# A change to a kernel

A Trainium2 kernel in raw Bass. Each change is traced through the code before it is run; then its result is given, and at the end why.

## The inputs

From the reference program:

~~~python
kernel_name = 'mk_adj_preln_d4_adj_r2_05f67f'
~~~

The reference program's inputs, by name, type and shape:

~~~text
x: float32 [32, 256, 128]
adj: float32 [32, 256, 256]
L0_gnn_W_t: float32 [128, 128]
L0_gnn_b_t: float32 [128]
L0_gnn_W_h: float32 [128, 128]
L0_gnn_theta: float32 [128, 128]
L1_gnn_gamma: float32 [128]
L1_gnn_beta: float32 [128]
L1_gnn_W_self: float32 [128, 128]
L1_gnn_W_neigh: float32 [128, 128]
L2_gnn_epsilon: float32 []
L2_gnn_W1: float32 [128, 512]
L2_gnn_b1: float32 [512]
L2_gnn_rms_weight: float32 [512]
L2_gnn_W2: float32 [512, 128]
L2_gnn_b2: float32 [128]
L3_gnn_fc_w: float32 [128, 1024]
L3_gnn_fc_b: float32 [1024]
L3_gnn_q_w: float32 [128, 1]
L3_gnn_q_b: float32 [1]
L3_gnn_k_w: float32 [128, 1]
L3_gnn_k_b: float32 [1]
L3_gnn_fp_w: float32 [1024, 128]
L3_gnn_fp_b: float32 [128]
~~~

## The kernel

This version passes the check below. Parts that the changes do not touch are left out, as marked.

~~~python
import concourse.bass as bass
from concourse import mybir
from contextlib import ExitStack
class Signal:
    def __init__(self, semaphore, per_pair):
        self.semaphore = semaphore
        self.per_pair = per_pair
    def at(self, pair, k=None):
        return pair * self.per_pair + (self.per_pair if k is None else k)
def due(count):
    return not isinstance(count, int) or count > 0
def four_layer_gnn_kernel(nc, x, adj, theta, w_h, w_t, b_t, gamma, beta, w_self, w_neigh, epsilon,
# ... lines 13 to 17 left out
    ACT = mybir.ActivationFunctionType
    B, N, D = x.shape
    P = 128
    HALVES = N // P
    R = 2 * HALVES
    PAIRS = B // 2
    HID = w1.shape[1]
    HB = HID // P
    HEADS = fc_w.shape[1] // D
    GROUPS = 2 * HEADS // 2
    GPG = GROUPS // 2
    QROWS = 96
# ... lines 30 to 36 stand in the diff
    x_v = x.rearrange("b n d -> (b n) d").rearrange("(t r p) d -> t p r d", r=R, p=P)
    out_v = out.rearrange("b n d -> (b n) d").rearrange("(b r p) d -> b p r d", r=HALVES, p=P)
    ctx = ExitStack()
    with ctx:
        def sb(name, shape, dt=fp32):
            return ctx.enter_context(nc.sbuf_tensor(name, shape, dt))
        def sem(name):
            return ctx.enter_context(nc.semaphore(name))
        def signal(name, per_pair=1):
            return Signal(sem(name), per_pair)
        ident = sb("ident", [P, P])
        ones = sb("ones", [P, P])
# ... lines 49 to 52 left out
        w2_sb = sb("w2_sb", [P, HB, D])
        b1_sb = sb("b1_sb", [P, HB])
        rmsw_sb = sb("rmsw_sb", [P, HB])
        gamma_sb = sb("gamma_sb", [P, 1])
        beta_sb = sb("beta_sb", [P, 1])
        w_head = sb("w_head", [P, HEADS * D])
        w_qk = sb("w_qk", [P, 3, 32])
        b_qk = sb("b_qk", [QROWS, 1])
        select = sb("select", [QROWS, 2 + 2 * HEADS])
        bt_rows = sb("bt_rows", [P, D])
        b2_rows = sb("b2_rows", [P, D])
        bfin_rows = sb("bfin_rows", [P, D])
        eps_col = sb("eps_col", [P, 1])
        bias_row = sb("bias_row", [1, 3 * D + 1])
        qkw_sb = sb("qkw_sb", [P, 2])
        qkb_sb = sb("qkb_sb", [1, 2])
# ... lines 69 to 78 stand in the diff
        x_in = sb("x_in", [P, R, D])
        X = [sb(f"X{i}", [P, R, D]) for i in range(2)]
        XH = [sb(f"XH{i}", [P, R, D]) for i in range(2)]
        ZH = [sb(f"ZH{i}", [P, R, D]) for i in range(2)]
        G = [sb(f"G{i}", [P, R, HEADS, D]) for i in range(2)]
        q_rows = [sb(f"q_rows{i}", [QROWS, 2 * N], bf16) for i in range(2)]
        k_rows = [sb(f"k_rows{i}", [QROWS, HEADS, 2 * N], bf16) for i in range(2)]
        st_e = sb("st_e", [P, R, 6])
        mv_e = sb("mv_e", [P, R, 2])
        lv_e = sb("lv_e", [P, R])
        rs_e = sb("rs_e", [P, R])
        xn_e = sb("xn_e", [P, R, D])
        h1_e = sb("h1_e", [P, R, D])
        ht_e = sb("ht_e", [P, R * P])
        y_e = sb("y_e", [P, R, D])
        het = sb("het", [P, R, D])
        gate = sb("gate", [P, R, D])
        mix = sb("mix", [P, R, D])
        elu = sb("elu", [P, R, D])
# ... lines 98 to 110 left out
        xn_l = sb("xn_l", [P, R, D])
        h2 = sb("h2", [P, R, D])
        zt = sb("zt", [P, R * P])
        hid = sb("hid", [P, HB, R * P])
        sq = sb("sq", [P, HB, R * P])
        rms_b = sb("rms_b", [P, R * P])
        x_b2 = sb("x_b2", [P, R, D])
        ht_l = sb("ht_l", [P, R * P])
        qk_f = sb("qk_f", [QROWS, 2 * N])
        qk_r = sb("qk_r", [QROWS, 2 * N])
        qk_s = sb("qk_s", [QROWS, 2 * N], bf16)
        S = [sb(f"S{i}", [P, 2, HALVES, N]) for i in range(SB)]
# ... lines 123 to 128 left out
        zf = [sb(f"zf{i}", [P, HALVES, D]) for i in range(2)]
        res = [sb(f"res{i}", [P, HALVES, D]) for i in range(2)]
        fc_sb = hid[:, 0:2, :].rearrange("p a n -> p (a n)")
        fct = hid[:, 2:4, :].rearrange("p a n -> p (a n)")
        fp_sb = sq[:, 0:2, :].rearrange("p a n -> p (a n)").rearrange("p (h d) -> p h d", d=D)
        fcb_cols = sq[:, 2:4, :].rearrange("p a n -> p (a n)").rearrange("p (h d) -> p h d", d=D)
        ws_sb = xn_l[:, 0, :]
# ... lines 136 to 163 left out
        e_xn = signal("e_xn", 3)
        e_h1 = signal("e_h1")
# ... lines 166 to 168 left out
        e_proj = signal("e_proj", 4)
        e_clamped = signal("e_clamped")
        e_gate = signal("e_gate", 3)
        e_hop0 = signal("e_hop0")
        e_dif = signal("e_dif")
        e_gated = signal("e_gated")
        e_mix = signal("e_mix")
        e_min = signal("e_min")
# ... lines 177 to 185 left out
        e_sp = signal("e_sp", 3)
        e_part = signal("e_part")
        e_x1 = signal("e_x1")
# ... lines 189 to 193 left out
        l_xn = signal("l_xn", 2)
        l_h2 = signal("l_h2")
# ... lines 196 to 198 left out
        l_hid = signal("l_hid", 4)
        l_sq = signal("l_sq", 4)
        l_sum = signal("l_sum", 3)
        l_ss_ps = signal("l_ss_ps")
        l_rms = signal("l_rms", 2)
        l_g = signal("l_g", 4)
        l_cl = signal("l_cl", 4)
        l_sig = signal("l_sig", 6)
        l_act = signal("l_act", 4)
        l_w2_ps = signal("l_w2_ps")
        l_xb = signal("l_xb")
# ... lines 210 to 219 stand in the diff
        h_max = signal("h_max", 16)
        h_neg = signal("h_neg", 8)
        h_leaky = signal("h_leaky", 8)
        h_exp = signal("h_exp", 8)
        h_rc = signal("h_rc", 8)
        h_norm = signal("h_norm", 8)
        h_tr = signal("h_tr", 16)
        h_et = signal("h_et", 16)
        h_av = signal("h_av", 16)
        f_z = signal("f_z", 2)
        f_c = signal("f_c", 2)
# ... lines 231 to 244 left out
        def _(sp):
            for dst, src in (
                (w_proj[:, 0:D], theta), (w_proj[:, D:2 * D], w_h), (w_proj[:, 2 * D:3 * D], w_t),
                (ws_sb, w_self), (w_l1[:, D:2 * D], w_neigh), (w1_sb[:, :], w1),
                (w2_sb[:, :, :], w2.rearrange("(b p) d -> p b d", p=P)),
# ... lines 250 to 259 left out
                (select[:, :], row_select),
            ):
                sp.dma_start(dst, src).then_inc(p_load, 16)
            with nc.allow_non_contiguous_dma(reason="three short vectors, once"):
                sp.dma_start(b1_sb[:, :], b1.rearrange("(b p) -> p b", p=P)).then_inc(p_load, 16)
                sp.dma_start(rmsw_sb[:, :], rms_w.rearrange("(b p) -> p b", p=P)).then_inc(p_load, 16)
# ... lines 266 to 273 left out
            def body(t, p, known):
                if mine(known, 3):
                    store(t - 3, 1)
                if known is None or known + 1 < PAIRS:
                    if due(l_mask.at(t - 1)):
                        sp.wait_ge(l_mask.semaphore, l_mask.at(t - 1))
                    if due(e_sums.at(t - 1)):
# ... lines 281 to 290 left out
        def _(pool):
            pool.memset(ident[:, :], 0.0).then_inc(p_pool, 1)
            pool.memset(ones[:, :], 1.0).then_inc(p_pool, 1)
            pool.memset(fence_pool[:, :], 0.0).then_inc(p_pool, 1)
# ... lines 295 to 298 left out
            def residual_bias(tl, q):
                pool.wait_ge(e_x1.semaphore, e_x1.at(tl))
                if due(l_x2.at(tl - 1)):
                    pool.wait_ge(l_x2.semaphore, l_x2.at(tl - 1))
                pool.tensor_tensor(x_b2[:, 0, :], X[q][:, 0, :], b2_rows[:, :], ALU.add)
                for r in range(1, R):
                    last = pool.tensor_tensor(x_b2[:, r, :], X[q][:, r, :], b2_rows[:, :], ALU.add)
                last.then_inc(l_xb.semaphore, 1)
            carried = [0]
            def carrier():
                carried[0] += 1
                column = 4 + carried[0] % 28
                return fence_pool[:, column:column + 1], fence_pool[:, 0:1], fence_pool[:, 1:2]
            def residual0(t, p):
                pool.wait_ge(e_elu.semaphore, e_elu.at(t))
                pool.tensor_tensor(X[p][:, :, :], x_in[:, :, :], mix[:, :, :], ALU.add)\
                    .then_inc(e_x0.semaphore, 1)
            def residual1(t, p):
                pool.wait_ge(e_part.semaphore, e_part.at(t))
# ... lines 318 to 360 stand in the diff
                    .then_inc(l_mask.semaphore, 1)
            def sum_squares(t, n):
                a, b = ((0, 1), (2, 3), (0, 2))[n]
                if n < 2:
                    pool.wait_ge(l_sq.semaphore, l_sq.at(t, 2 * n + 2))
                else:
# ... lines 367 to 386 stand in the diff
                for k in range(4):
                    row = S[u % SB][:, k // 2, k % 2, :]
                    last = pool.tensor_scalar(row, row, rc[u % SB][:, k:k + 1], 1.0, ALU.mult, ALU.mult)
                last.then_inc(h_norm.semaphore, 1)
            def final_out(pair, g, q):
                pool.wait_ge(f_s.semaphore, f_s.at(pair, 3 * g + 3))
                if due(stored[g].at(pair - 1)):
                    pool.wait_ge(stored[g].semaphore, stored[g].at(pair - 1))
                pool.tensor_tensor(res[g][:, :, :], XH[q][:, HALVES * g:HALVES * g + HALVES, :], zf[g][:, :, :],
                                   ALU.add)\
                    .then_inc(f_res.semaphore, 1)
            def body(t, p, known):
# ... lines 399 to 405 stand in the diff
                if late:
# ... lines 407 to 434 stand in the diff
                    normalise(t - 2, 2)
                if late:
                    silu_block(t - 1, 2)
# ... lines 438 to 451 stand in the diff
            iterations(pool, body)
        @block.scalar
        def _(act):
            act.preload_act_table_set("natural_log_exp_and_others")
            act.wait_ge(p_weights, 5)
            def adj_evac(t, p, g):
                act.wait_ge(e_adj_tr.semaphore, e_adj_tr.at(t, g + 1))
                if g == 0:
                    if due(e_masked.at(t - 1)):
                        act.wait_ge(e_masked.semaphore, e_masked.at(t - 1))
                for m in range(HALVES):
# ... lines 463 to 487 left out
            def gate_sigmoid(t):
                flat = gate[:, :, :].rearrange("p r d -> p (r d)")
                act.wait_ge(e_clamped.semaphore, e_clamped.at(t))
                act.activation(flat, flat, ACT.Exp, scale=-1.0).then_inc(e_gate.semaphore, 1)
                act.wait_ge(e_gate.semaphore, e_gate.at(t, 1))
                act.activation(flat, flat, ACT.Ln, bias=1.0).then_inc(e_gate.semaphore, 1)
                act.wait_ge(e_gate.semaphore, e_gate.at(t, 2))
                act.activation(flat, flat, ACT.Exp, scale=-1.0).then_inc(e_gate.semaphore, 1)
            def elu_exp(t):
                flat = elu[:, :, :].rearrange("p r d -> p (r d)")
                act.wait_ge(e_min.semaphore, e_min.at(t))
                act.activation(flat, flat, ACT.Exp).then_inc(e_expm.semaphore, 1)
            def softplus(t):
                flat = softp[:, :, :].rearrange("p r d -> p (r d)")
                act.wait_ge(e_pre.semaphore, e_pre.at(t))
                act.activation(flat, pre[:, :, :].rearrange("p r d -> p (r d)"), ACT.Abs).then_inc(e_sp.semaphore, 1)
                act.wait_ge(e_sp.semaphore, e_sp.at(t, 1))
                act.activation(flat, flat, ACT.Exp, scale=-1.0).then_inc(e_sp.semaphore, 1)
                act.wait_ge(e_sp.semaphore, e_sp.at(t, 2))
                act.activation(flat, flat, ACT.Ln, bias=1.0).then_inc(e_sp.semaphore, 1)
# ... lines 508 to 510 left out
            def hid_evac(t, b):
                act.wait_ge(l_hid_ps.semaphore, l_hid_ps.at(t, b + 1))
                act.activation(hid[:, b, :], ps_l[:, :], ACT.Identity, bias=b1_sb[:, b:b + 1])\
                    .then_inc(l_hid.semaphore, 1)
            def square(t, b):
                act.wait_ge(l_hid.semaphore, l_hid.at(t, b + 1))
                act.activation(sq[:, b, :], hid[:, b, :], ACT.Square).then_inc(l_sq.semaphore, 1)
            def rms(t):
                act.wait_ge(l_ss_ps.semaphore, l_ss_ps.at(t))
                act.activation(rms_b[:, :], ps_l[:, :], ACT.Ln, bias=rms_guard[:, 0:1], scale=1.0 / HID)\
                    .then_inc(l_rms.semaphore, 1)
                act.wait_ge(l_rms.semaphore, l_rms.at(t, 1))
                act.activation(rms_b[:, :], rms_b[:, :], ACT.Exp, scale=-0.5).then_inc(l_rms.semaphore, 1)
            def half(i):
                return sq[:, 2 * i:2 * i + 2, :].rearrange("p b n -> p (b n)")
            def silu_exp(t, i):
                act.wait_ge(l_cl.semaphore, l_cl.at(t, 2 * i + 2))
# ... lines 528 to 537 left out
            def g_evac(t, q, k):
                act.wait_ge(l_g_ps.semaphore, l_g_ps.at(t, k + 1))
                if k == 0:
                    if due(h_av.at(t - 2)):
# ... lines 542 to 553 left out
            def et_evac(pair, u, j):
                act.wait_ge(h_tr.semaphore, h_tr.at(pair, 2 * u + j + 1))
                if due(h_av.at(pair, 2 * u + j - 1)):
# ... lines 557 to 559 left out
            def final_sigmoid(pair, g):
                flat = zf[g][:, :, :].rearrange("p r d -> p (r d)")
                act.wait_ge(f_c.semaphore, f_c.at(pair, g + 1))
                act.activation(flat, flat, ACT.Exp, scale=-1.0).then_inc(f_s.semaphore, 1)
                act.wait_ge(f_s.semaphore, f_s.at(pair, 3 * g + 1))
                act.activation(flat, flat, ACT.Ln, bias=1.0).then_inc(f_s.semaphore, 1)
                act.wait_ge(f_s.semaphore, f_s.at(pair, 3 * g + 2))
                act.activation(flat, flat, ACT.Exp, scale=-1.0).then_inc(f_s.semaphore, 1)
            def body(t, p, known):
                early, late, heads, tail = (mine(known, back) for back in range(4))
                if tail:
# ... lines 571 to 573 left out
                if tail:
# ... lines 575 to 582 left out
                if tail:
# ... lines 584 to 596 left out
                if tail:
# ... lines 598 to 608 left out
                if tail:
# ... lines 610 to 623 left out
                if tail:
# ... lines 625 to 711 left out
                if late:
                    g_evac(t - 1, 1 - p, 7)
            iterations(act, body)
        @block.vector
        def _(dve):
            dve.memset(w_qk[:, :, :], 0.0).then_inc(p_zeroed, 1)
            dve.memset(bq_prod[:, :, :], 0.0).then_inc(p_zeroed, 1)
            dve.memset(qkb_row[:, :, :], 0.0).then_inc(p_zeroed, 1)
            dve.memset(ln_guard[:, :], 1e-5)
            dve.memset(rms_guard[:, :], 1e-6)
            dve.memset(fcb_cols, 0.0).then_inc(p_zeroed, 1)
# ... lines 723 to 728 stand in the diff
                                      qkw_sb[:, kind:kind + 1], None, ALU.mult)
                    dve.tensor_scalar(qkb_row[:, part, 8 * kind:8 * kind + 8], qkb_row[:, part, 8 * kind:8 * kind + 8],
                                      qkb_sb[:, kind:kind + 1], None, ALU.add)
            for h in range(HEADS):
                last = dve.tensor_scalar(fcb_cols[:, h, :], fcb_cols[:, h, :], fcb_sb[:, h:h + 1], None, ALU.add)
            last.then_inc(p_products, 1)
            dve.wait_ge(p_pe, 1)
            dve.tensor_copy(bt_rows[:, :], ps_e[:, 0:D])
            dve.tensor_copy(b2_rows[:, :], ps_e[:, D:2 * D])
            dve.tensor_copy(eps_col[:, :], ps_e[:, 3 * D:3 * D + 1]).then_inc(p_rows, 1)
            dve.wait_ge(p_rows, 1)
            dve.wait_ge(p_pool, 4)
            dve.tensor_scalar(eps_ident[:, :], ident[:, :], eps_col[:, 0:1], None, ALU.mult).then_inc(p_weights, 1)
            dve.wait_ge(p_pe, 2)
            dve.tensor_copy(bfin_rows[:, :], ps_l[:, 0:D]).then_inc(p_weights, 1)
# ... lines 744 to 757 left out
            def carrier():
                carried[0] += 1
                return fence[:, carried[0] % 16:carried[0] % 16 + 1]
            def stats(t, k, src, st, mv, s_bn, s_mv):
# ... lines 762 to 765 left out
                dve.memset(carrier(), 0.0)
# ... lines 767 to 769 left out
            def apply(t, k, dst, src, mv, rs, s_rs, sig):
                dve.wait_ge(s_rs.semaphore, s_rs.at(t, k))
                for r in range(R):
                    last = dve.tensor_scalar(dst[:, r, :], src[:, r, :], mv[:, r, 0:1], rs[:, r:r + 1],
                                             ALU.subtract, ALU.mult)
# ... lines 775 to 779 left out
            def degrees(t):
                dve.wait_ge(e_sums.semaphore, e_sums.at(t))
                dve.tensor_scalar(degc[:, 0:4], sums[:, 0:4], 1e-6, 1e-19, ALU.add, ALU.max)
                dve.tensor_scalar(degc[:, 4:12], sums[:, :], 1e-19, None, ALU.max).then_inc(e_degc.semaphore, 1)
            def degree_masks(t):
                dve.wait_ge(e_scl.semaphore, e_scl.at(t))
                dve.scalar_tensor_tensor(out=s_in_out[:, :], in0=sums[:, :], scalar=0.0,
                                              in1=scl[:, 4:12], op0=ALU.not_equal, op1=ALU.mult)\
                    .then_inc(e_masked.semaphore, 1)
                dve.wait_ge(e_masked.semaphore, e_masked.at(t))
                dve.tensor_scalar(neg_s_out[:, :], s_in_out[:, 4:8], -1.0, None, ALU.mult).then_inc(e_norms.semaphore, 1)
            def proj_evac(t, r):
                dve.wait_ge(e_proj_ps.semaphore, e_proj_ps.at(t, r + 1))
                dve.tensor_scalar(y_e[:, r, :], ps_e[:, 0:D], scl[:, r:r + 1], None, ALU.mult)
                dve.tensor_copy(het[:, r, :], ps_e[:, D:2 * D])
                dve.tensor_tensor(gate[:, r, :], ps_e[:, 2 * D:3 * D], bt_rows[:, :], ALU.add)\
                    .then_inc(e_proj.semaphore, 1)
            def hop0_evac(t):
                dve.wait_ge(e_hop0.semaphore, e_hop0.at(t))
                for r in range(R):
                    last = dve.scalar_tensor_tensor(out=mix[:, r, :], in0=ps_e[:, r * D:(r + 1) * D],
# ... lines 801 to 812 stand in the diff
                                         in1=mix[:, :, :], op0=ALU.add, op1=ALU.max)\
                    .then_inc(e_elu.semaphore, 1)
            def stats0(t):
                dve.wait_ge(x_loaded.semaphore, x_loaded.at(t))
                if due(e_xn.at(t - 1)):
                    dve.wait_ge(e_xn.semaphore, e_xn.at(t - 1))
                stats_e(t, 1, x_in)
            def stats1(t, p):
                dve.wait_ge(e_x0.semaphore, e_x0.at(t))
# ... lines 822 to 827 stand in the diff
            def normed0(t):
                apply(t, 1, xn_e, x_in, mv_e, rs_e, e_rs, e_xn)
            def normed1(t):
                apply(t, 3, xn_e, h1_e, mv_e, rs_e, e_rs, e_xn)
            def ht1_evac(t):
                dve.wait_ge(e_tr1.semaphore, e_tr1.at(t))
                dve.tensor_scalar(ht_e[:, :], ps_e[:, :], gamma_sb[:, 0:1], beta_sb[:, 0:1],
                                       ALU.mult, ALU.add)\
                    .then_inc(e_ht1.semaphore, 1)
            def u_evac(t, i):
                dve.wait_ge(e_u_ps.semaphore, e_u_ps.at(t, i + 1))
                if i == 0:
                    dve.wait_ge(e_norms.semaphore, e_norms.at(t))
                for n in range(2):
                    r = 2 * i + n
                    dve.tensor_scalar(y_e[:, r, :], ps_e[:, n * 2 * D + D:(n + 1) * 2 * D],
                                      s_in_out[:, r:r + 1], None, ALU.mult)
# ... lines 845 to 847 left out
            def hop1_evac(t):
                dve.wait_ge(e_hop1.semaphore, e_hop1.at(t))
                for r in range(R):
                    last = dve.scalar_tensor_tensor(out=pre[:, r, :], in0=ps_e[:, r * D:(r + 1) * D],
                                                    scalar=neg_s_out[:, r:r + 1], in1=u1[:, r, :],
                                                    op0=ALU.mult, op1=ALU.add)
                last.then_inc(e_pre.semaphore, 1)
            def softplus_part(t, p):
                dve.wait_ge(e_sp.semaphore, e_sp.at(t, 1))
                dve.scalar_tensor_tensor(out=pre[:, :, :], in0=pre[:, :, :], scalar=0.0,
                                         in1=X[p][:, :, :], op0=ALU.max, op1=ALU.add)\
                    .then_inc(e_part.semaphore, 1)
            def stats2(t, q):
                dve.wait_ge(e_x1.semaphore, e_x1.at(t))
                stats_l(t, 1, X[q])
            def normed_x1(t, q):
# ... lines 864 to 875 stand in the diff
                if due(f_res.at(t - 2)):
                    dve.wait_ge(f_res.semaphore, f_res.at(t - 2))
                dve.tensor_tensor(XH[q][:, :, :].rearrange("p r d -> p (r d)"), ps_l[:, :],
                                       x_b2[:, :, :].rearrange("p r d -> p (r d)"), ALU.add)\
                    .then_inc(l_x2.semaphore, 1)
                dve.wait_ge(l_x2.semaphore, l_x2.at(t))
# ... lines 882 to 899 stand in the diff
                dve.wait_ge(l_split.semaphore, l_split.at(t))
# ... lines 901 to 907 stand in the diff
            def head_max(pair, u, j, q):
                if j == 0:
                    if due(h_tr.at(pair, 2 * (u - SB) + 2)):
                        dve.wait_ge(h_tr.semaphore, h_tr.at(pair, 2 * (u - SB) + 2))
                    dve.wait_ge(h_qk.semaphore, h_qk.at(pair, 2 * u + 2))
                    dve.memset(carrier(), 0.0)
                g = u // GPG
                for i in range(HALVES):
                    last = dve.tensor_tensor_reduce(S[u % SB][:, j, i, :], ps_s[j][:, i * N:(i + 1) * N],
                                                    M[q][:, HALVES * g + i, :], 1.0, -3e38, ALU.add, ALU.max,
                                                    mx[u % SB][:, 2 * j + i:2 * j + i + 1])
                last.then_inc(h_max.semaphore, 1)
            def head_leaky(pair, u):
                b = u % SB
                dve.wait_ge(h_max.semaphore, h_max.at(pair, 2 * u + 2))
                dve.tensor_scalar(ng[b][:, :], mx[b][:, :], -1.0, None, ALU.mult).then_inc(h_neg.semaphore, 1)
                flat = S[b][:, :, :, :].rearrange("p j i n -> p (j i n)")
                dve.scalar_tensor_tensor(out=flat, in0=flat, scalar=SLOPE, in1=flat, op0=ALU.mult, op1=ALU.max)
                dve.wait_ge(h_neg.semaphore, h_neg.at(pair, u + 1))
                dve.scalar_tensor_tensor(out=nm[b][:, :], in0=mx[b][:, :], scalar=-SLOPE, in1=ng[b][:, :],
                                              op0=ALU.mult, op1=ALU.min)\
                    .then_inc(h_leaky.semaphore, 1)
            def head_recip(pair, u):
                dve.wait_ge(h_exp.semaphore, h_exp.at(pair, u + 1))
                dve.reciprocal(rc[u % SB][:, :], sm[u % SB][:, :]).then_inc(h_rc.semaphore, 1)
            def final_in(pair, g, q):
                dve.wait_ge(l_zh.semaphore, l_zh.at(pair))
                dve.wait_ge(h_av.semaphore, h_av.at(pair, 8 * (g + 1)))
                flat = zf[g][:, :, :].rearrange("p r d -> p (r d)")
                dve.tensor_tensor(flat, ps_o[g][:, 0:HALVES * D],
# ... lines 938 to 943 stand in the diff
                    head_max(t - 2, 0, 0, p)
                if early:
                    stats0(t)
                if late:
                    stats2(t - 1, 1 - p)
                if heads:
                    head_max(t - 2, 0, 1, p)
                    head_leaky(t - 2, 0)
                if early:
                    degrees(t)
                    normed0(t)
                if late:
# ... lines 956 to 961 stand in the diff
                    head_max(t - 2, 1, 0, p)
                    head_max(t - 2, 1, 1, p)
                if early:
                    proj_evac(t, 0)
                if heads:
                    head_leaky(t - 2, 1)
                if early:
                    proj_evac(t, 1)
                if heads:
                    head_recip(t - 2, 0)
                if early:
                    proj_evac(t, 2)
                if heads:
                    head_max(t - 2, 2, 0, p)
                if tail:
# ... lines 977 to 982 stand in the diff
                if early:
                    hop0_evac(t)
# ... lines 985 to 1008 stand in the diff
                    head_max(t - 2, 4, 0, p)
                if early:
                    normed1(t)
                if heads:
                    head_max(t - 2, 4, 1, p)
                    head_leaky(t - 2, 4)
                if early:
                    ht1_evac(t)
                if late:
                    residual2(t - 1, 1 - p)
                if heads:
                    head_recip(t - 2, 3)
                if early:
                    u_evac(t, 0)
                if heads:
                    head_max(t - 2, 5, 0, p)
                if early:
# ... lines 1026 to 1031 stand in the diff
                if early:
                    hop1_evac(t)
                if heads:
                    head_recip(t - 2, 4)
                if early:
# ... lines 1037 to 1045 stand in the diff
                    qk_rows(t - 1, 1 - p)
                if heads:
                    head_recip(t - 2, 5)
                    head_max(t - 2, 7, 0, p)
                    head_max(t - 2, 7, 1, p)
                    head_leaky(t - 2, 7)
                    head_recip(t - 2, 6)
            iterations(dve, body)
        @block.tensor
        def _(pe):
            def mm(dst, left, right, start=True, stop=True):
                return pe.matmul(dst, left, right, start=start, stop=stop)
# ... lines 1058 to 1062 left out
            for h in range(HEADS):
                last = mm(ps_l[:, 0:D], fcb_cols[:, h, :], fp_sb[:, h, :], start=False, stop=(h == HEADS - 1))
            last.then_inc(p_pe, 1)
            for h in range(HEADS):
# ... lines 1067 to 1070 left out
            for h in range(HEADS):
# ... lines 1072 to 1081 left out
            def adj_transpose(t, p, g):
                if g == 0:
                    pe.wait_ge(adj_in[p], (t - p) * 8 + 16)
                    if due(e_pre.at(t - 1)):
# ... lines 1086 to 1093 left out
            def transpose0(t):
                pe.wait_ge(e_xn.semaphore, e_xn.at(t, 1))
                pe.wait_ge(e_at.semaphore, e_at.at(t, 2))
                transposes(ps_e, xn_e).then_inc(e_tr0.semaphore, 1)
            def project(t, r):
                if r == 0:
                    pe.wait_ge(e_ht0.semaphore, e_ht0.at(t))
                else:
                    pe.wait_ge(e_proj.semaphore, e_proj.at(t, r))
# ... lines 1103 to 1110 left out
            def hop0(t, p):
                pe.wait_ge(e_proj.semaphore, e_proj.at(t, 4))
                hop(t, p, e_hop0)
            def transpose1(t):
                pe.wait_ge(e_xn.semaphore, e_xn.at(t, 3))
# ... lines 1116 to 1128 left out
            def neighbour_sum(t, q):
                pe.wait_ge(l_h2.semaphore, l_h2.at(t))
                if due(l_features.at(t - 1)):
                    pe.wait_ge(l_features.semaphore, l_features.at(t - 1))
                for g in range(2):
                    for m in range(HALVES):
                        pe.matmul(ps_l[:, g * N:(g + 1) * N], h2[:, HALVES * g + m, :], AT[q][:, g, m, :],
                                  start=(m == 0), stop=False, skip_group_check=True)
                    for i in range(HALVES):
                        last = pe.matmul(ps_l[:, g * N + i * P:g * N + (i + 1) * P], h2[:, HALVES * g + i, :],
# ... lines 1139 to 1147 left out
            def squares_sum(t):
                pe.wait_ge(l_sum.semaphore, l_sum.at(t))
                pe.wait_ge(l_hid.semaphore, l_hid.at(t))
                mm(ps_l[:, :], ones[:, :], sq[:, 0, :]).then_inc(l_ss_ps.semaphore, 1)
            def down(t):
                pe.wait_ge(l_act.semaphore, l_act.at(t))
                for r in range(R):
                    for b in range(HB):
                        last = mm(ps_l[:, r * D:(r + 1) * D], hid[:, b, r * P:(r + 1) * P], w2_sb[:, b, :],
                                  start=(b == 0), stop=(b == HB - 1))
                last.then_inc(l_w2_ps.semaphore, 1)
            def transpose3(t):
                pe.wait_ge(l_xn.semaphore, l_xn.at(t, 2))
                transposes(ps_l, xn_l).then_inc(l_tr.semaphore, 1)
            def queries_keys(t):
                pe.wait_ge(l_ht.semaphore, l_ht.at(t))
                mm(ps_l[0:QROWS, :], w_qk[:, :, :].rearrange("p a n -> p (a n)"), ht_l[:, :])\
                    .then_inc(l_qk_ps.semaphore, 1)
            def head_features(t, k):
                if k == 0:
                    pe.wait_ge(l_split.semaphore, l_split.at(t, 1))
                else:
                    pe.wait_ge(l_features.semaphore, l_features.at(t, k))
                mm(ps_l[:, :], ht_l[:, (k // 2) * P:(k // 2 + 1) * P], w_head[:, 512 * (k % 2):512 * (k % 2) + 512])\
                    .then_inc(l_g_ps.semaphore, 1)
# ... lines 1173 to 1178 stand in the diff
                for i in range(HALVES):
                    last = mm(ps_s[j][:, i * N:(i + 1) * N], q_rows[q][:, g * N + i * P:g * N + (i + 1) * P],
                              k_rows[q][:, h, g * N:(g + 1) * N])
                last.then_inc(h_qk.semaphore, 1)
            def head_transpose(pair, u, j):
                pe.wait_ge(h_norm.semaphore, h_norm.at(pair, u + 1))
                if due(h_et.at(pair, 2 * u + j - 1)):
                    pe.wait_ge(h_et.semaphore, h_et.at(pair, 2 * u + j - 1))
                for m in range(HALVES):
                    for i in range(HALVES):
                        last = pe.transpose(ps_t[j][:, m * N + i * P:m * N + (i + 1) * P],
                                            S[u % SB][:, j, i, m * P:(m + 1) * P], ident[:, :])
                last.then_inc(h_tr.semaphore, 1)
            def attend(pair, u, j, q):
                g, h = u // GPG, 2 * (u % GPG) + j
# ... lines 1194 to 1196 left out
                if h == 0:
                    if due(f_z.at(pair - 1, g + 1)):
                        pe.wait_ge(f_z.semaphore, f_z.at(pair - 1, g + 1))
                for i in range(HALVES):
                    for m in range(HALVES):
                        last = pe.matmul(ps_o[g][:, i * D:(i + 1) * D], ET[j][:, m, i * P:(i + 1) * P],
                                         G[q][:, HALVES * g + m, h, :],
                                         start=(h == 0 and i == 0 and m == 0),
                                         stop=(h == HEADS - 1 and m == HALVES - 1), skip_group_check=True)
                last.then_inc(h_av.semaphore, 1)
            def body(t, p, known):
                early, late, heads, tail = (mine(known, back) for back in range(4))
# ... lines 1209 to 1213 left out
                if tail:
# ... lines 1215 to 1218 left out
                if tail:
# ... lines 1220 to 1228 left out
                if tail:
# ... lines 1230 to 1235 left out
                if tail:
# ... lines 1237 to 1241 left out
                if tail:
# ... lines 1243 to 1342 left out
def row_select(heads):
    import numpy as _np
    select = _np.zeros((96, 2 + 2 * heads), _np.float32)
    for part in range(3):
        for h in range(heads):
            q, k = 32 * part + h, 32 * part + heads + h
            select[q, 0] = 1.0
            select[k, 1] = 1.0
            select[k, 2 + h] = 1.0
            select[q, 2 + heads + h] = 1.0
    return select
def kernel(**inputs):
# ... lines 1355 to 1368 left out
    select = row_select(8)
    arrays["row_select_dram"] = select
    args.append(nc.dram_tensor("row_select_dram", select.shape, _mybir.dt.float32, kind="ExternalInput").ap())
# ... lines 1372 to 1376 left out
~~~

## The check

Each version is built for the chip and then run in the instruction-level simulator with its race detector on. The run must end, and the outputs must be finite and agree with the reference within bounds. A version can fail by a data race, a semaphore race, a deadlock, NaN or inf, wrong values, a read of memory that it has not written, or a refusal by the build. The simulator fills memory that was never written with NaN and refuses most reads of bytes that still belong to an earlier tile.

## Change 1, to the kernel above

~~~diff
--- before.py
+++ after.py
@@ -30,7 +30,6 @@
     SLOPE = 0.01
     NEG = -1e9
     FLOOR = -40.0
-    HUGE = 3e38
     SB = 4
     LOADED = 16
     adj_v = adj.rearrange("b n m -> (b n) m").rearrange("(t r p) m -> t p r m", r=R, p=P)
@@ -69,10 +68,10 @@
         qkb_row = sb("qkb_row", [1, 3, 32])
         fcb_sb = sb("fcb_sb", [P, HEADS])
         bq_prod = sb("bq_prod", [P, 3, 32])
+        fence = sb("fence", [P, 16])
+        fence_pool = sb("fence_pool", [P, 32])
         ln_guard = sb("ln_guard", [P, 1])
         rms_guard = sb("rms_guard", [P, 1])
-        fence = sb("fence", [P, 16])
-        fence_pool = sb("fence_pool", [P, 32])
         A = [sb(f"A{i}", [P, R, N]) for i in range(2)]
         AT = [sb(f"AT{i}", [P, 2, HALVES, N]) for i in range(2)]
         M = [sb(f"M{i}", [P, R, N]) for i in range(2)]
@@ -210,10 +209,12 @@
         l_x2 = signal("l_x2")
         l_tr = signal("l_tr")
         l_ht = signal("l_ht")
-        l_zh = signal("l_zh", 2)
+        l_zh = signal("l_zh")
         l_qk_ps = signal("l_qk_ps")
-        l_split = signal("l_split", 5)
+        l_split = signal("l_split", 4)
+        l_rest = signal("l_rest")
         l_rows = signal("l_rows")
+        l_late_rows = signal("l_late_rows")
         l_g_ps = signal("l_g_ps", 8)
         l_features = signal("l_features", 8)
         h_qk = signal("h_qk", 16)
@@ -318,43 +319,15 @@
                 pool.wait_ge(e_sp.semaphore, e_sp.at(t))
                 pool.tensor_tensor(X[p][:, :, :], pre[:, :, :], softp[:, :, :], ALU.add)\
                     .then_inc(e_x1.semaphore, 1)
-            def gate_clamp(t):
-                pool.wait_ge(e_proj.semaphore, e_proj.at(t))
-                pool.tensor_tensor(*carrier(), ALU.add)
-                pool.tensor_scalar(gate[:, :, :], gate[:, :, :], HUGE, FLOOR, ALU.min, ALU.max)\
-                    .then_inc(e_clamped.semaphore, 1)
-            def elu_min(t):
-                pool.wait_ge(e_mix.semaphore, e_mix.at(t))
-                pool.tensor_tensor(*carrier(), ALU.add)
-                pool.tensor_scalar(elu[:, :, :], mix[:, :, :], 0.0, -HUGE, ALU.min, ALU.max)\
-                    .then_inc(e_min.semaphore, 1)
-            def relu1(t):
-                pool.wait_ge(e_xn.semaphore, e_xn.at(t, 2))
-                pool.tensor_tensor(*carrier(), ALU.add)
-                pool.tensor_scalar(h1_e[:, :, :], h1_e[:, :, :], HUGE, 0.0, ALU.min, ALU.max)\
-                    .then_inc(e_h1.semaphore, 1)
-            def relu2(t):
-                pool.wait_ge(l_xn.semaphore, l_xn.at(t, 1))
-                pool.tensor_tensor(*carrier(), ALU.add)
-                pool.tensor_scalar(h2[:, :, :], xn_l[:, :, :], HUGE, 0.0, ALU.min, ALU.max)\
-                    .then_inc(l_h2.semaphore, 1)
-            def relu3_bias(t, q):
-                pool.wait_ge(l_xn.semaphore, l_xn.at(t, 2))
-                pool.tensor_tensor(*carrier(), ALU.add)
-                if due(f_z.at(t - 2)):
-                    pool.wait_ge(f_z.semaphore, f_z.at(t - 2))
-                    pool.tensor_tensor(*carrier(), ALU.add)
-                pool.tensor_scalar(ZH[q][:, :, :], xn_l[:, :, :], HUGE, 0.0, ALU.min, ALU.max)\
-                    .then_inc(l_zh.semaphore, 1)
-                pool.wait_ge(l_zh.semaphore, l_zh.at(t, 1))
-                pool.tensor_tensor(ZH[q][:, 0, :], ZH[q][:, 0, :], bfin_rows[:, :], ALU.add)
-                for r in range(1, R):
-                    last = pool.tensor_tensor(ZH[q][:, r, :], ZH[q][:, r, :], bfin_rows[:, :], ALU.add)
-                last.then_inc(l_zh.semaphore, 1)
+            def mix_up(t):
+                pool.wait_ge(e_dif.semaphore, e_dif.at(t))
+                pool.wait_ge(e_gate.semaphore, e_gate.at(t))
+                pool.tensor_tensor(mix[:, :, :], mix[:, :, :], gate[:, :, :], ALU.mult).then_inc(e_gated.semaphore, 1)
+                pool.wait_ge(e_gated.semaphore, e_gated.at(t))
+                pool.tensor_tensor(mix[:, :, :], mix[:, :, :], het[:, :, :], ALU.add).then_inc(e_mix.semaphore, 1)
             def mask(t, q):
                 if due(h_max.at(t - 2)):
                     pool.wait_ge(h_max.semaphore, h_max.at(t - 2))
-                    pool.tensor_tensor(*carrier(), ALU.add)
                 pool.wait_ge(e_sums.semaphore, e_sums.at(t))
                 pool.tensor_tensor(*carrier(), ALU.add)
                 pool.tensor_scalar(M[q][:, :, :], A[q][:, :, :], -1.0, -NEG, ALU.add, ALU.mult)\
@@ -367,20 +340,25 @@
                     pool.wait_ge(l_sum.semaphore, l_sum.at(t, 2))
                 pool.tensor_tensor(sq[:, a, :], sq[:, a, :], sq[:, b, :], ALU.add)\
                     .then_inc(l_sum.semaphore, 1)
-            def silu_clamp(t, b):
-                pool.wait_ge(l_g.semaphore, l_g.at(t, b + 1))
-                pool.tensor_tensor(*carrier(), ALU.add)
-                pool.tensor_scalar(sq[:, b, :], hid[:, b, :], HUGE, FLOOR, ALU.min, ALU.max)\
-                    .then_inc(l_cl.semaphore, 1)
+            def rms_scale(t, b):
+                pool.wait_ge(l_rms.semaphore, l_rms.at(t))
+                pool.tensor_tensor(hid[:, b, :], hid[:, b, :], rms_b[:, :], ALU.mult).then_inc(l_g.semaphore, 1)
             def silu_block(t, b):
                 pool.wait_ge(l_sig.semaphore, l_sig.at(t, 5 + b // 2))
                 pool.tensor_tensor(hid[:, b, :], hid[:, b, :], sq[:, b, :], ALU.mult)\
                     .then_inc(l_act.semaphore, 1)
-            def final_clamp(pair, g):
-                flat = zf[g][:, :, :].rearrange("p r d -> p (r d)")
-                pool.wait_ge(f_z.semaphore, f_z.at(pair, g + 1))
+            def qk_rest(t):
+                pool.wait_ge(l_split.semaphore, l_split.at(t, 2))
+                pool.tensor_tensor(qk_r[:, :], qk_f[:, :], qk_s[:, :], ALU.subtract).then_inc(l_rest.semaphore, 1)
+            def key_rows(t, q):
+                if due(h_qk.at(t - 2)):
+                    pool.wait_ge(h_qk.semaphore, h_qk.at(t - 2))
+                pool.wait_ge(l_split.semaphore, l_split.at(t))
                 pool.tensor_tensor(*carrier(), ALU.add)
-                pool.tensor_scalar(flat, flat, HUGE, FLOOR, ALU.min, ALU.max).then_inc(f_c.semaphore, 1)
+                for h in range(HEADS - HEADS // 2, HEADS):
+                    last = pool.tensor_scalar(k_rows[q][:, h, :], qk_s[:, :], select[:, 2 + h:3 + h],
+                                              select[:, 2 + HEADS + h:3 + HEADS + h], ALU.mult, ALU.add)
+                last.then_inc(l_late_rows.semaphore, 1)
             def normalise(pair, u):
                 pool.wait_ge(h_rc.semaphore, h_rc.at(pair, u + 1))
                 pool.tensor_tensor(*carrier(), ALU.add)
@@ -399,7 +377,6 @@
                 early, late, heads, tail = (mine(known, back) for back in range(4))
                 if late:
                     mask(t - 1, 1 - p)
-                    relu2(t - 1)
                     residual_bias(t - 1, 1 - p)
                 if tail:
                     normalise(t - 3, 7)
@@ -407,28 +384,22 @@
                     sum_squares(t - 1, 0)
                 if heads:
                     normalise(t - 2, 0)
-                if tail:
-                    final_clamp(t - 3, 1)
-                if early:
-                    gate_clamp(t)
                 if late:
                     sum_squares(t - 1, 1)
                     sum_squares(t - 1, 2)
                 if tail:
                     final_out(t - 3, 1, 1 - p)
+                if early:
+                    mix_up(t)
                 if heads:
                     normalise(t - 2, 1)
                 if early:
-                    elu_min(t)
                     residual0(t, p)
                 if late:
-                    silu_clamp(t - 1, 0)
-                    silu_clamp(t - 1, 1)
-                    silu_clamp(t - 1, 2)
-                    silu_clamp(t - 1, 3)
-                if early:
-                    relu1(t)
-                if late:
+                    rms_scale(t - 1, 0)
+                    rms_scale(t - 1, 1)
+                    rms_scale(t - 1, 2)
+                    rms_scale(t - 1, 3)
                     silu_block(t - 1, 0)
                     silu_block(t - 1, 1)
                 if heads:
@@ -438,14 +409,14 @@
                     silu_block(t - 1, 3)
                 if heads:
                     normalise(t - 2, 3)
-                if late:
-                    relu3_bias(t - 1, 1 - p)
-                if heads:
                     normalise(t - 2, 4)
+                if late:
+                    qk_rest(t - 1)
                 if early:
                     residual1(t, p)
-                if heads:
-                    final_clamp(t - 2, 0)
+                if late:
+                    key_rows(t - 1, 1 - p)
+                if heads:
                     final_out(t - 2, 0, p)
                     normalise(t - 2, 5)
                     normalise(t - 2, 6)
@@ -723,6 +694,8 @@
             dve.wait_ge(p_load, 16 * 23)
             dve.wait_ge(p_zeroed, 4)
             dve.tensor_tensor(w_l1[:, 0:D], ws_sb, w_l1[:, D:2 * D], ALU.add)
+            for b in range(HB):
+                dve.tensor_scalar(w2_sb[:, b, :], w2_sb[:, b, :], rmsw_sb[:, b:b + 1], None, ALU.mult)
             for part in range(3):
                 for kind in range(2):
                     dve.tensor_scalar(bq_prod[:, part, 8 * kind:8 * kind + 8], fcb_sb[:, :],
@@ -801,12 +774,12 @@
                                                     scalar=scl[:, r:r + 1], in1=het[:, r, :],
                                                     op0=ALU.mult, op1=ALU.subtract)
                 last.then_inc(e_dif.semaphore, 1)
-            def mix_up(t):
-                dve.wait_ge(e_dif.semaphore, e_dif.at(t))
-                dve.wait_ge(e_gate.semaphore, e_gate.at(t))
-                dve.tensor_tensor(mix[:, :, :], mix[:, :, :], gate[:, :, :], ALU.mult).then_inc(e_gated.semaphore, 1)
-                dve.wait_ge(e_gated.semaphore, e_gated.at(t))
-                dve.tensor_tensor(mix[:, :, :], mix[:, :, :], het[:, :, :], ALU.add).then_inc(e_mix.semaphore, 1)
+            def gate_clamp(t):
+                dve.wait_ge(e_proj.semaphore, e_proj.at(t))
+                dve.tensor_scalar(gate[:, :, :], gate[:, :, :], FLOOR, None, ALU.max).then_inc(e_clamped.semaphore, 1)
+            def elu_min(t):
+                dve.wait_ge(e_mix.semaphore, e_mix.at(t))
+                dve.tensor_scalar(elu[:, :, :], mix[:, :, :], 0.0, None, ALU.min).then_inc(e_min.semaphore, 1)
             def elu_out(t):
                 dve.wait_ge(e_expm.semaphore, e_expm.at(t))
                 dve.scalar_tensor_tensor(out=mix[:, :, :], in0=elu[:, :, :], scalar=-1.0,
@@ -822,6 +795,9 @@
                 stats_e(t, 2, X[p])
             def normed_x0(t, p):
                 apply(t, 2, h1_e, X[p], mv_e, rs_e, e_rs, e_xn)
+            def relu1(t):
+                dve.wait_ge(e_xn.semaphore, e_xn.at(t, 2))
+                dve.tensor_scalar(h1_e[:, :, :], h1_e[:, :, :], 0.0, None, ALU.max).then_inc(e_h1.semaphore, 1)
             def stats_h1(t):
                 dve.wait_ge(e_h1.semaphore, e_h1.at(t))
                 stats_e(t, 3, h1_e)
@@ -864,12 +840,13 @@
                 if due(l_zh.at(t - 1)):
                     dve.wait_ge(l_zh.semaphore, l_zh.at(t - 1))
                 apply(t, 1, xn_l, X[q], mv_l, rs_l, l_rs, l_xn)
-            def rms_scale(t, b):
-                if b == 0:
-                    dve.wait_ge(l_rms.semaphore, l_rms.at(t))
-                dve.scalar_tensor_tensor(out=hid[:, b, :], in0=hid[:, b, :], scalar=rmsw_sb[:, b:b + 1],
-                                              in1=rms_b[:, :], op0=ALU.mult, op1=ALU.mult)\
-                    .then_inc(l_g.semaphore, 1)
+            def relu2(t):
+                dve.wait_ge(l_xn.semaphore, l_xn.at(t, 1))
+                dve.tensor_scalar(h2[:, :, :], xn_l[:, :, :], 0.0, None, ALU.max).then_inc(l_h2.semaphore, 1)
+            def silu_clamp(t, b):
+                dve.wait_ge(l_g.semaphore, l_g.at(t, b + 1))
+                dve.tensor_scalar(sq[:, b, :], hid[:, b, :], rmsw_sb[:, b:b + 1], FLOOR, ALU.mult, ALU.max)\
+                    .then_inc(l_cl.semaphore, 1)
             def residual2(t, q):
                 dve.wait_ge(l_w2_ps.semaphore, l_w2_ps.at(t))
                 dve.wait_ge(l_xb.semaphore, l_xb.at(t))
@@ -882,18 +859,25 @@
                 stats_l(t, 2, XH[q])
             def h3(t, q):
                 apply(t, 2, xn_l, XH[q], mv_l, rs_l, l_rs, l_xn)
+            def h3_bias(t, q):
+                dve.wait_ge(l_xn.semaphore, l_xn.at(t, 2))
+                if due(f_z.at(t - 2)):
+                    dve.wait_ge(f_z.semaphore, f_z.at(t - 2))
+                for r in range(R):
+                    last = dve.scalar_tensor_tensor(out=ZH[q][:, r, :], in0=xn_l[:, r, :], scalar=0.0,
+                                                    in1=bfin_rows[:, :], op0=ALU.max, op1=ALU.add)
+                last.then_inc(l_zh.semaphore, 1)
             def qk_split(t):
                 dve.wait_ge(l_qk_ps.semaphore, l_qk_ps.at(t))
                 dve.tensor_scalar(qk_f[:, :], ps_l[0:QROWS, :], b_qk[:, 0:1], None, ALU.add)\
                     .then_inc(l_split.semaphore, 1)
                 dve.wait_ge(l_split.semaphore, l_split.at(t, 1))
                 dve.tensor_copy(qk_s[:, :], qk_f[:, :]).then_inc(l_split.semaphore, 1)
-                dve.wait_ge(l_split.semaphore, l_split.at(t, 2))
-                dve.tensor_tensor(qk_r[:, :], qk_f[:, :], qk_s[:, :], ALU.subtract).then_inc(l_split.semaphore, 1)
-                dve.wait_ge(l_split.semaphore, l_split.at(t, 3))
+            def qk_later(t):
+                dve.wait_ge(l_rest.semaphore, l_rest.at(t))
                 dve.tensor_copy(qk_s[32:64, :], qk_r[32:64, :])
                 dve.tensor_copy(qk_s[64:96, :], qk_r[64:96, :]).then_inc(l_split.semaphore, 1)
-                dve.wait_ge(l_split.semaphore, l_split.at(t, 4))
+                dve.wait_ge(l_split.semaphore, l_split.at(t, 3))
                 dve.tensor_tensor(qk_s[64:96, :], qk_r[64:96, :], qk_s[64:96, :], ALU.subtract)\
                     .then_inc(l_split.semaphore, 1)
             def qk_rows(t, q):
@@ -901,7 +885,7 @@
                 if due(h_qk.at(t - 2)):
                     dve.wait_ge(h_qk.semaphore, h_qk.at(t - 2))
                 dve.tensor_scalar(q_rows[q][:, :], qk_s[:, :], select[:, 0:1], select[:, 1:2], ALU.mult, ALU.add)
-                for h in range(HEADS):
+                for h in range(HEADS - HEADS // 2):
                     last = dve.tensor_scalar(k_rows[q][:, h, :], qk_s[:, :], select[:, 2 + h:3 + h],
                                              select[:, 2 + HEADS + h:3 + HEADS + h], ALU.mult, ALU.add)
                 last.then_inc(l_rows.semaphore, 1)
@@ -938,6 +922,10 @@
                                        ZH[q][:, HALVES * g:HALVES * g + HALVES, :].rearrange("p r d -> p (r d)"),
                                        ALU.add)\
                     .then_inc(f_z.semaphore, 1)
+            def final_clamp(pair, g):
+                flat = zf[g][:, :, :].rearrange("p r d -> p (r d)")
+                dve.wait_ge(f_z.semaphore, f_z.at(pair, g + 1))
+                dve.tensor_scalar(flat, flat, FLOOR, None, ALU.max).then_inc(f_c.semaphore, 1)
             def body(t, p, known):
                 early, late, heads, tail = (mine(known, back) for back in range(4))
                 if heads:
@@ -956,6 +944,8 @@
                     normed_x1(t - 1, 1 - p)
                 if tail:
                     head_recip(t - 3, 7)
+                if late:
+                    relu2(t - 1)
                 if early:
                     degree_masks(t)
                 if heads:
@@ -977,6 +967,10 @@
                     final_in(t - 3, 1, 1 - p)
                 if early:
                     proj_evac(t, 3)
+                if tail:
+                    final_clamp(t - 3, 1)
+                if early:
+                    gate_clamp(t)
                 if heads:
                     head_max(t - 2, 2, 1, p)
                     head_leaky(t - 2, 2)
@@ -985,24 +979,25 @@
                 if heads:
                     head_recip(t - 2, 1)
                 if early:
-                    mix_up(t)
+                    elu_min(t)
                 if heads:
                     head_max(t - 2, 3, 0, p)
                 if early:
                     elu_out(t)
                     stats1(t, p)
                 if late:
-                    rms_scale(t - 1, 0)
-                    rms_scale(t - 1, 1)
+                    silu_clamp(t - 1, 0)
+                    silu_clamp(t - 1, 1)
                 if heads:
                     head_max(t - 2, 3, 1, p)
                 if late:
-                    rms_scale(t - 1, 2)
-                    rms_scale(t - 1, 3)
+                    silu_clamp(t - 1, 2)
+                    silu_clamp(t - 1, 3)
                 if heads:
                     head_leaky(t - 2, 3)
                 if early:
                     normed_x0(t, p)
+                    relu1(t)
                     stats_h1(t)
                 if heads:
                     head_recip(t - 2, 2)
@@ -1026,6 +1021,7 @@
                     u_evac(t, 1)
                 if late:
                     h3(t - 1, 1 - p)
+                    h3_bias(t - 1, 1 - p)
                 if heads:
                     head_max(t - 2, 5, 1, p)
                     head_leaky(t - 2, 5)
@@ -1037,9 +1033,11 @@
                     softplus_part(t, p)
                 if late:
                     qk_split(t - 1)
+                    qk_later(t - 1)
                 if heads:
                     head_max(t - 2, 6, 0, p)
                     final_in(t - 2, 0, p)
+                    final_clamp(t - 2, 0)
                     head_max(t - 2, 6, 1, p)
                     head_leaky(t - 2, 6)
                 if late:
@@ -1173,6 +1171,8 @@
             def scores(pair, u, j, q):
                 if u == 0 and j == 0:
                     pe.wait_ge(l_rows.semaphore, l_rows.at(pair))
+                if u == GPG // 2 and j == 0:
+                    pe.wait_ge(l_late_rows.semaphore, l_late_rows.at(pair))
                 if due(h_max.at(pair, 2 * u + j - 1)):
                     pe.wait_ge(h_max.semaphore, h_max.at(pair, 2 * u + j - 1))
                 g, h = u // GPG, 2 * (u % GPG) + j
~~~

### Trace

1. Hunks in order.
- `HUGE` goes.
- `fence` and `fence_pool` are declared earlier.
- `l_zh` goes 2 to 1 and `l_split` 5 to 4; `l_rest` and `l_late_rows` are new.
- Pool loses `gate_clamp`, `elu_min`, `relu1`, `relu2`, `relu3_bias`, `silu_clamp` and `final_clamp`. It gains `mix_up`, `rms_scale`, `qk_rest` and `key_rows`. `mask` loses one carrier, and the Pool body is reordered.
- The DVE prologue scales `w2_sb` by `rmsw_sb`. DVE takes the seven removed jobs (the third as `h3_bias`) and gives up four. `qk_split` is cut in two, and `qk_rows` covers heads 0..3.
- PE `scores` gains a wait on `l_late_rows` at u = 2.

2. Algebra of the SiLU. Old: g = hid·rmsw·rms_b, clamp in `sq`, then hid·sigmoid. New: Pool makes hid = hid·rms_b, DVE writes sq = max(hid·rmsw, FLOOR), and Pool multiplies hid·sq, so rmsw is missing from the product. `w2_sb[:, b, :]` is multiplied by `rmsw_sb[:, b:b + 1]`. Both come from the "(b p)" layout, and `down` contracts hid[:, b] over the same partitions, so the factor returns exactly once. The scaling stands in the prologue, outside the body, so it is not compounded.

3. Is `w2_sb` loaded before the scaling, and scaled before `down` reads it? DVE waits `p_load, 16 * 23`. Some of the loads are left out, so whether 23 is the full total cannot be counted here. The following instructions already rely on that wait for `fcb_sb` and `qkw_sb`. Towards PE, `down` waits l_act ← Pool ← l_sig ← ACT ← l_cl ← DVE `silu_clamp`, which is later on the FIFO DVE queue than the scaling.

4. Buffers `hid`, `sq` and `rms_b`. `rms_scale` waits l_rms at 2t+2. That follows l_ss_ps, which follows `squares_sum` waiting l_hid and l_sum, so the squares have read hid. `silu_clamp(b)` waits l_g at 4t+b+1, after PE read sq[:, 0] and Pool read the rest. `silu_block(b)` overwrites hid only after l_sig, hence after l_cl for its half. Can ACT overwrite `rms_b` at t+1 under Pool's reads? `rms(t+1)` waits l_ss_ps(t+1), which needs Pool's l_sum(t+1), and those sums lie behind `silu_block(t, ·)`, whose waits follow all reads of rms_b for that half. By the third block both halves are done. Closed.

5. The gate path. `gate_clamp` waits e_proj at 4t+4, all incremented by earlier DVE instructions. ACT waits e_clamped. Pool `mix_up` waits e_dif and e_gate, and rereads mix only after e_gated. Could `proj_evac(t+1)` overwrite gate or het under Pool? DVE passed `elu_min(t)`, which waits e_mix(t). Could `hop0_evac(t+1)` overwrite mix under `residual0(t)`? `stats1` waits e_x0(t). Both are ordered.

6. The ReLUs. `relu1` waits e_xn(t,2), and `stats_h1` waits e_h1. `relu2` writes h2, which PE read in `neighbour_sum(t-1)`; DVE `residual2(t-1)` already waited l_w2_ps, later on PE. `h3` overwrites xn_l only after that same chain for t. `h3_bias` computes max(xn,0)+bfin, the old value, and leaves xn_l intact for `transpose3`. `bfin_rows` is written by DVE itself; the wait on l_xn, incremented by a much later DVE instruction, orders it.

7. Counts of `l_zh` and ZH. One increment per pair; `final_in` waits pair+1. ZH[q] overwritten at pair t needs `final_in(t-2, 1)`: f_z at 2(t-1). In iteration T = t+1 that is `final_in(t - 3, 1, ...)`, earlier in DVE's body. No self-deadlock. f_z and f_c come in order (pair,1), (pair,2). `zf` reuse: in the iterations where `late` holds, `residual2` waits f_res(T-3) before `final_in(T-2,0)`.

8. The split. Increments: qk_f → 4t+1, qk_s → 4t+2, two copies → 4t+3, last subtract → 4t+4. Pool `qk_rest` waits 4t+2 and DVE `qk_later` waits l_rest at t+1, so qk_s is not overwritten while Pool reads it. The second wait is 4t+3, matching. `head_features` waits 4t+1, still the PSUM evacuation.

9. Does the next pair's `qk_split` overwrite qk_s under Pool's `key_rows`? No direct wait exists on DVE. In iteration T, `qk_split(T-1)` is behind `head_max(T-2, 5, 1)`. The wait issued with `head_max(T-2, 5, 0)` is h_qk at 16(T-2)+12, so PE finished scores for u = 5, j = 1. PE completes matmuls in program order, and u = 2 waited `l_late_rows.at(pair)` = T-1, which is the end of `key_rows(T-2)`. The suspicion ends there.

10. k_rows coverage. HEADS = 8 and GPG = 4, so GPG//2 = 2. h = 2·(u%4)+j gives 0..3 for u = 0,1 and 4..7 for u = 2,3. Pool writes range(4, 8), DVE range(4). The first late head is at exactly u = 2, j = 0; u = 6,7 come later. Reuse of k_rows[q] waits h_qk(t-2) on both engines. `select` reached SBUF before l_split could be incremented, since DVE waited p_load.

11. Deadlock, Pool against DVE, iteration T.
- `mix_up` follows norm 0, the sums and `final_out(T-3,1)`. Their DVE inputs (recip 0, `final_clamp`) precede `elu_min`.
- norm 1 needs recip 1, before `elu_min`. `residual0` needs `elu_out`, before `silu_clamp`. `rms_scale` then frees silu_clamp.
- `residual2` needs silu_block 3, behind norm 2, whose recip 2 is earlier.
- `qk_later` needs `qk_rest`, behind norm 3 and norm 4; recip 3 and recip 4 both precede `qk_split`.
- `final_in(T-2,0)` needs attends through u = 3, thus norm 3, ahead of qk_rest.
- Pool `final_out` and norm 5 need `final_clamp` and recip 5, which do not wait on them.

No cycle shows. ACT's and most of PE's order is left out; h_exp and l_rms are demanded by DVE's position as they were before.

12. Legality. Pool touches only SBUF in all its new work. `silu_clamp` mixes a pointer and an immediate, as `normalise` does. `key_rows` has two fp32 pointers, the same dtype. The ScalarE chain keeps a finite exponent since FLOOR remains, and `max` with FLOOR alone changes nothing for finite data. The `mask` carrier removed leaves both waits ahead of the remaining carrier. `HUGE` appears in no printed line. The allocation move adds no bytes.

13. Weighing. No fault was followed to an end. The riskiest new access is Pool's `key_rows` read of single-buffered qk_s against DVE's next `qk_split`, closed by `dve.wait_ge(h_qk.semaphore, h_qk.at(pair, 2 * u + 2))` at u = 5 together with PE's `l_late_rows` wait. Left over are the unseen load total and the ACT order. The forecast is that the version should pass.

Verdict before the run: it passes the check (chance of passing: 83 in 100).

### Result

The version passed the check.

## Why change 1 passed

A near version failed with a data race:

~~~text
RaceCondition: Serialization hazard (Pool instruction with Q7 core 4 reading SBUF partitions 64-79 then Pool instruction with Q7 core 0 reading SBUF partitions 64-79): the earlier instruction is Pool instruction #35 and engine Pool is only synchronized with Pool instructions through #34 when the current instruction issues; two Q7 cores both reading, or both writing, the same 16 SBUF partitions at the same time can corrupt data and hang the Pool engine (seen on trn2 hardware). Make the Pool engine wait for the earlier instruction's completion before it issues the current one.
Earlier instruction:
[cut]
~~~

From that version to this one (the hunks that bear on the fault; one other is left out):

~~~diff
--- before.py
+++ after.py
@@ -348,16 +348,11 @@
                 pool.tensor_tensor(hid[:, b, :], hid[:, b, :], sq[:, b, :], ALU.mult)\
                     .then_inc(l_act.semaphore, 1)
-            def qk_rest(t, n):
-                pool.wait_ge(l_split.semaphore, l_split.at(t, n + 2))
-                if n == 0:
-                    pool.tensor_tensor(qk_r[:, :], qk_f[:, :], qk_s[:, :], ALU.subtract)\
-                        .then_inc(l_rest.semaphore, 1)
-                else:
-                    pool.tensor_tensor(qk_s[64:96, :], qk_r[64:96, :], qk_s[64:96, :], ALU.subtract)\
-                        .then_inc(l_rest.semaphore, 1)
+            def qk_rest(t):
+                pool.wait_ge(l_split.semaphore, l_split.at(t, 2))
+                pool.tensor_tensor(qk_r[:, :], qk_f[:, :], qk_s[:, :], ALU.subtract).then_inc(l_rest.semaphore, 1)
             def key_rows(t, q):
                 if due(h_qk.at(t - 2)):
                     pool.wait_ge(h_qk.semaphore, h_qk.at(t - 2))
-                pool.wait_ge(l_rest.semaphore, l_rest.at(t))
+                pool.wait_ge(l_split.semaphore, l_split.at(t))
                 pool.tensor_tensor(*carrier(), ALU.add)
                 for h in range(HEADS - HEADS // 2, HEADS):
@@ -417,9 +412,8 @@
                     normalise(t - 2, 4)
                 if late:
-                    qk_rest(t - 1, 0)
+                    qk_rest(t - 1)
                 if early:
                     residual1(t, p)
                 if late:
-                    qk_rest(t - 1, 1)
                     key_rows(t - 1, 1 - p)
                 if heads:
@@ -881,9 +875,12 @@
                 dve.tensor_copy(qk_s[:, :], qk_f[:, :]).then_inc(l_split.semaphore, 1)
             def qk_later(t):
-                dve.wait_ge(l_rest.semaphore, l_rest.at(t, 1))
+                dve.wait_ge(l_rest.semaphore, l_rest.at(t))
                 dve.tensor_copy(qk_s[32:64, :], qk_r[32:64, :])
                 dve.tensor_copy(qk_s[64:96, :], qk_r[64:96, :]).then_inc(l_split.semaphore, 1)
+                dve.wait_ge(l_split.semaphore, l_split.at(t, 3))
+                dve.tensor_tensor(qk_s[64:96, :], qk_r[64:96, :], qk_s[64:96, :], ALU.subtract)\
+                    .then_inc(l_split.semaphore, 1)
             def qk_rows(t, q):
-                dve.wait_ge(l_rest.semaphore, l_rest.at(t))
+                dve.wait_ge(l_split.semaphore, l_split.at(t))
                 if due(h_qk.at(t - 2)):
                     dve.wait_ge(h_qk.semaphore, h_qk.at(t - 2))
~~~

The riskiest place is the bf16 split of queries and keys, newly shared between Pool and DVE. `qk_rest` reads `qk_f[:, :]` and `qk_s[:, :]`, and every other new Pool operand printed also starts at partition 0. Consecutive Pool instructions therefore give each 16-partition block to the same Q7 core. The one subtraction on `qk_s[64:96, :]` is in `qk_later` on DVE, between `dve.wait_ge(l_split.semaphore, l_split.at(t, 3))` and the fourth increment, for which `key_rows` waits.

The near version issued that subtraction from Pool. The message puts core 0 on partitions 64-79, as an operand starting at 64 does, while an earlier instruction's core 4 read the same block, as an operand starting at 0 does. Its `l_split` wait covers the first `qk_rest` through `l_rest`, but not `residual1`, issued between the two. The report is cut, so `residual1` as #35 is likely.

The deciding rule is the message's: two Q7 cores may not both read, or both write, the same 16 partitions unordered. The skill page on GPSIMD adds that consecutive Pool instructions are no barrier between cores.

On a chip. No chip run of this version is shown, and a pass in the simulator leaves that open.

The trace in hindsight. The forecast was right. Steps 8 and 9 closed the counts and the reuse of `qk_s`, and step 11 the order between Pool and DVE. Step 1 is false: "the third as `h3_bias`"; in its own list `relu3_bias` is the fifth job, and the third is `relu1`. Step 12 checked memory and dtypes of the new Pool work but never the start partition against neighbouring Pool instructions, the hazard that broke the near version. The pass settles, for the simulator, step 3's doubt about the left-out load total and step 11's about ACT and PE order, both of which rested on unseen lines.

To carry over. When work moves to Pool, compare each operand's start partition with those of the operands that the Pool instructions before it access in the same direction (both reading, or both writing); where they differ and blocks of 16 partitions overlap, look for a wait or an explicit drain that covers every earlier one, including an unrelated instruction issued in between.
